# A change to a kernel

A Trainium2 kernel in raw Bass. Each change is traced through the code before it is run; then its result is given, and at the end why.

## The inputs

From the reference program:

~~~python
kernel_name = 'mk_xattn_ffn_d1_seqx_r8_0a059a'
~~~

The reference program's inputs, by name, type and shape:

~~~text
x: float32 [4, 256, 256]
ctx_1024: float32 [4, 256, 128]
L0_xattn_in_proj_w: float32 [256, 128]
L0_xattn_conv_w: float32 [256, 4]
L0_xattn_conv_b: float32 [256]
L0_xattn_x_proj_w: float32 [40, 256]
L0_xattn_dt_proj_w: float32 [256, 8]
L0_xattn_dt_proj_b: float32 [256]
L0_xattn_A_log: float32 [256, 16]
L0_xattn_D: float32 [256]
L0_ffn_Wg: float32 [256, 8]
L0_ffn_w1: float32 [8, 256, 1024]
L0_ffn_w2: float32 [8, 1024, 256]
~~~

## The kernel

This version passes the check below. Parts that the changes do not touch are left out, as marked.

~~~python
from contextlib import ExitStack
import numpy as np
import concourse.bass as bass
from concourse import mybir
F32 = mybir.dt.float32
F32R = mybir.dt.float32r
BF16 = mybir.dt.bfloat16
U32 = mybir.dt.uint32
ALU = mybir.AluOpType
ACT = mybir.ActivationFunctionType
AX = mybir.AxisListType
P = 128
B, L, DM = 4, 256, 256
DC = 128
DI, DS, TAPS, DR = 256, 16, 4, 8
EC = DI // P
T = B * L
TILES = T // P
BT = L // P
NE, TOPK, DFF = 8, 2, 1024
CAP = (5 * T * TOPK // NE + 3) // 4
SLOTS = NE * CAP
ET = (CAP + P - 1) // P
EROWS = [min(P, CAP - t * P) for t in range(ET)]
FC = DFF // P
KC = DM // P
ROW = DM + 2
DROPPED = 8192.0
EPS = 1e-5
CB, DSK, CONVW, ALOG = 0, 1, 2, 2 + TAPS
DTB = ALOG + DS
NCH = DTB + 1
CID, CTRI, CDST = 0, P, 2 * P
CIOTA = CDST + TILES
CBASE = CIOTA + NE
CEND = CBASE + BT * NE
NCONST = CEND + BT * NE
BC = 2 * DS
XPC = 2 * BC
WP = 4
FP = FC // WP
PAIRS = DS // 2
STEPS = B * PAIRS
DRING = 4
CASTS = 2
HRING = 3
SUMS = 2
SLOTS_DA = 2
W1_LATER = 4
EXP_SET = "natural_log_exp_and_others"
YBANK, CBANK, BBANK, WBANK, DABANK = 0, 1, 2, 3, 4
V0BANK = DABANK + 2
XBANK = [CBANK] + [BBANK] * (B - 1)
TOPAT, PLACEAT, PICKAT, SLOTAT = 2 * BT * NE, 4 * BT * NE, 6 * BT * NE, 10 * BT * NE
FAR = 8192.0
HALVED = (0, 1, 3, 9, 17) + tuple(PAIRS * b + p for b in range(1, B) for p in (0, 5)) + (28, 30, 31)
def halves(g):
    return sum(1 for n in HALVED if n <= g)
def c_bank(g):
    return WBANK if g == STEPS - 1 else CBANK
def cols(b):
    return slice(b * L, (b + 1) * L)
def tiles_range(b):
    return range(b * BT, (b + 1) * BT)
def tiles_of(b):
    return slice(b * BT, (b + 1) * BT)
def build(nc, x, ctx_t, inproj_t, xproj_t, dt_small, conv_w, chan, wg, w1, w2, consts, slot_numbers, sel,
          out):
    xe_dram = nc.dram_tensor("expert_rows", [SLOTS, ROW], F32, kind="Internal").ap()
    b_dram = nc.dram_tensor("b_rows", [B, DS, L], F32, kind="Internal").ap()
    with ExitStack() as ctx:
        def alloc(stack, name, shape, dt=F32):
            return stack.enter_context(nc.sbuf_tensor(name, shape, dt))
        def sb(name, shape, dt=F32):
            return alloc(ctx, name, shape, dt)
        cst = sb("cst", [P, NCONST])
        ident = cst[:, CID:CID + P]
        ch = sb("ch", [P, EC, NCH])
        x1 = sb("x1", [P, TILES, DM])
        wgs = sb("wgs", [P, KC, NE])
        w1raw = sb("w1raw", [P, KC, DFF])
        w2raw = sb("w2raw", [P, FC, DM])
        w1hi = sb("w1hi", [P, KC, DFF], F32R)
        w1lo = sb("w1lo", [P, KC, DFF], F32R)
        anegs = sb("anegs", [P, EC, DS])
        tri = sb("tri", [P, P], BF16)
        ones = sb("ones", [P, P], BF16)
# ... lines 88 to 110 left out
        sloti = sb("sloti", [P, TILES, TOPK], U32)
        gates = sb("gates", [P, NE * ET, 1])
        dst = sb("dst", [P, NE * ET, 1], U32)
        xe = sb("xe", [P, ET, ROW])
        xrow = sb("xrow", [P, TILES, TOPK, ROW])
        meta0 = sb("meta0", [P, ET, 2])
        numbers = sb("numbers", [P, CAP])
        takes = sb("takes", [P, BT, CAP], F32R)
# ... lines 119 to 121 left out
        def sm(name, shape, dt=F32):
            return alloc(scan_mem, name, shape, dt)
# ... lines 124 to 155 left out
        eot = sb("eot", [P, KC, CAP])
        eo = sb("eo", [P, ET, DM])
        so_far = sb("so_far", [P, ET, DM])
        ps = ctx.enter_context(nc.psum_tensor("ps", [P, 8, 2 * L], F32))
        y = ps[:, YBANK, :].rearrange("p (t e) -> p t e", e=DI)
        def by_chunk(bank):
            return ps[:, bank, :].rearrange("p (c t) -> p c t", c=EC)
        def places(b):
            bank = DABANK if b == B - 1 else BBANK
            return ps[:, bank, 0:BT * NE].rearrange("p (t e) -> p t e", e=NE)
        def decays(r):
            return ps[:, DABANK + 2 * r:DABANK + 2 * r + 2, :]
        s = {n: ctx.enter_context(nc.semaphore(n)) for n in (
# ... lines 169 to 176 left out
            "w1hi_done w1lo_done w2hi_done w2lo_done xet_psum xthi_done xtlo_done meta_done "
            "h_psum hthi_done htlo_done o_psum o_done r_psum last_psum so_far_set so_far_in0 so_far_in1 so_far_in2 r_done res_out x1_out dve_step").split()}
        block = ctx.enter_context(nc.Block())
        @block.sync
        def _(sp):
# ... lines 182 to 191 left out
            def spread_b(b):
                sp.wait_ge(s["brow_done"], b + 1)
                sp.dma_start(b_dram[b], brow[0:DS, :]).then_inc(s["brow_out"], 16)
                sp.wait_ge(s["brow_out"], 16 * (b + 1))
                if b >= 2:
                    sp.wait_ge(s["dbu_done"], PAIRS * (b - 1) - 1)
                for name, n0, n1 in (("b_lo_in", 0 if b else 2 * CASTS, PAIRS), ("b_hi_in", PAIRS, DS)):
                    sp.dma_start(bsb[b % 2][:, n0:n1, :], b_dram[b:b + 1, n0:n1, :].to_broadcast([P, n1 - n0, L])
                                 ).then_inc(s[name], 16)
            def x1_to_out(b):
                sp.wait_ge(s["x1_done"], b + 1)
                sp.dma_start(out[cols(b)].rearrange("(t p) d -> p t d", p=P), x1[:, tiles_of(b), :]
                             ).then_inc(s["x1_out"], 16)
            spread_b(0)
            sp.wait_ge(s["fill_made"], 1)
            sp.dma_start(xe_dram.rearrange("(t p) r -> p t r", p=P),
                         fill[:, None, :].to_broadcast([P, SLOTS // P, ROW])).then_inc(s["xe_filled"], 16)
            spread_b(1)
            spread_b(2)
# ... lines 211 to 218 left out
            def rows_in(e):
                sp.dma_start(xe[:, 0:2, :], xe_dram[e * CAP:e * CAP + 2 * P].rearrange("(t p) r -> p t r", p=P)).then_inc(s["xe_in"], 16)
                sp.dma_start(xe[0:EROWS[2], 2, :], xe_dram[e * CAP + 2 * P:(e + 1) * CAP]).then_inc(s["xe_in"], 16)
            sp.wait_ge(s["scattered0"], 16 * (B - 1) * BT * TOPK)
            rows_in(0)
            x1_to_out(3)
            def w1_load(e):
                sp.wait_ge(s["w1hi_done"], WP * e)
                sp.wait_ge(s["w1lo_done"], WP * e)
                sp.dma_start(w1raw[:], w1[e]).then_inc(s["w1_in"], 16)
            w1_load(1)
            for e in range(1, NE):
                if e == 1:
# ... lines 232 to 234 left out
                    sp.dma_start(meta0[:, 0:2, :], xe_dram[0:2 * P, DM:ROW].rearrange("(t p) r -> p t r", p=P)
                                 ).then_inc(s["meta_in"], 16)
                    sp.dma_start(meta0[0:EROWS[2], 2, :], xe_dram[2 * P:CAP, DM:ROW]
                                 ).then_inc(s["meta_in"], 16)
                if e > 1:
# ... lines 240 to 247 left out
            sp.wait_ge(s["x1_out"], 16 * B)
            sp.wait_ge(s["res_out"], 16 * NE * ET)
        @block.gpsimd
        def _(pool):
# ... lines 252 to 256 left out
            def z_rstd(n, tiles):
                pool.wait_ge(s["z_stats"], n)
                nc.gpsimd.tensor_scalar(vz[:, tiles], mvz[:, tiles, 1], EPS, None, ALU.add).then_inc(s["z_var"], 1)
                pool.wait_ge(s["z_var"], n)
                nc.gpsimd.tensor_tensor(rz[:, tiles], vz[:, tiles], nhalf[:, tiles], ALU.pow
                                        ).then_inc(s["z_rstd"], 1)
                pool.wait_ge(s["z_rstd"], n)
                nc.gpsimd.tensor_tensor(pmz[:, tiles], mvz[:, tiles, 0], rz[:, tiles], ALU.mult
                                        ).then_inc(s["z_mean"], 1)
                pool.wait_ge(s["z_mean"], n)
                nc.gpsimd.tensor_scalar(nmz[:, tiles], pmz[:, tiles], -1.0, None, ALU.mult
                                        ).then_inc(s["z_scale"], 1)
            pool.wait_ge(s["inp_in"], 16)
            pool.wait_ge(s["cw_in"], 16)
            nc.gpsimd.tensor_tensor(cwb[:], cwb[:], inps[:, None, :].to_broadcast([P, TAPS, DI]), ALU.mult
                                    ).then_inc(s["cw_done"], 1)
            pool.wait_ge(s["a_exp"], 1)
            nc.gpsimd.tensor_scalar(anegs[:], anegs[:], -1.0, None, ALU.mult).then_inc(s["a_neg"], 1)
            pool.wait_ge(s["small_in"], 32)
            z_rstd(1, tiles_of(0))
            nc.gpsimd.tensor_copy(tri[:], cst[:, CTRI:CTRI + P])
            nc.gpsimd.tensor_copy(xrow[:, :, :, DM + 1], cst[:, CDST:CDST + TILES, None].to_broadcast([P, TILES, TOPK])
                                  ).then_inc(s["const_done"], 1)
            def drive(j):
# ... lines 281 to 288 left out
                nc.gpsimd.tensor_tensor(
                    dbu[j % DRING][:], du[:, :, None, cols(b)].to_broadcast([P, EC, 2, L]),
                    bsb[b % 2][:, None, 2 * p:2 * p + 2, :].to_broadcast([P, EC, 2, L]), ALU.mult
                ).then_inc(s["dbu_done"], 1)
            def softplus_d(b):
                pool.wait_ge(s["sp_exp"], b + 1)
                nc.gpsimd.tensor_scalar(spd, spe, 1.0, -1.0, ALU.add, ALU.add).then_inc(s["sp_d"], 1)
            def softplus_w(b):
                pool.wait_ge(s["sp_t"], b + 1)
                pool.wait_ge(s["sp_d"], b + 1)
                nc.gpsimd.tensor_tensor(spt, spt, spd, ALU.subtract).then_inc(s["sp_w"], 1)
            def softplus_delta(b):
                pool.wait_ge(s["sp_ln"], b + 1)
                pool.wait_ge(s["sp_w"], b + 1)
                nc.gpsimd.tensor_tensor(delta[:, :, cols(b)], spl, spt, ALU.add).then_inc(s["delta_done"], EC)
            def delta_u(b):
                pool.wait_ge(s["delta_done"], EC * (b + 1))
                nc.gpsimd.tensor_tensor(du[:, :, cols(b)], delta[:, :, cols(b)], u[:, :, cols(b)], ALU.mult
                                        ).then_inc(s["du_done"], 1)
            def add_x(b):
                pool.wait_ge(s["gate_done"], b + 1)
                nc.gpsimd.tensor_tensor(x1[:, tiles_of(b), :], x1[:, tiles_of(b), :], xnat[:, tiles_of(b), :], ALU.add
                                        ).then_inc(s["x1_done"], 1)
            def row_rstd(b):
                pool.wait_ge(s["ln_var"], b + 1)
                nc.gpsimd.tensor_scalar(vx[:, tiles_of(b)], mvx[:, tiles_of(b), 1], EPS, None, ALU.add
                                        ).then_inc(s["ln_eps"], 1)
                pool.wait_ge(s["ln_eps"], b + 1)
                nc.gpsimd.tensor_tensor(rx[:, tiles_of(b)], vx[:, tiles_of(b)], nhalf[:, tiles_of(b)], ALU.pow
                                        ).then_inc(s["ln_rstd"], 1)
            def send(j):
                b = j // BT
                pool.wait_ge(s["gates_done"], b + 1)
                pool.wait_ge(s["slots_done"], b + 1)
                pool.wait_ge(s["xn_done"], j + 1)
                for k in range(TOPK):
                    nc.gpsimd.indirect_dma_start(
                        xe_dram, bass.IndirectOffsetOnAxis(ap=sloti[:, j, k:k + 1], axis=0),
                        xrow[:, j, k, :], None, bounds_check=SLOTS - 1, oob_is_err=False
                    ).then_inc(s["scattered0"], 16)
            for j in range(1, STEPS):
# ... lines 330 to 334 left out
                if b >= 0 and b + 1 < B:
                    if p == 3:
                        softplus_d(b + 1)
                        if b == 0:
                            z_rstd(2, slice(BT, TILES))
                        softplus_w(b + 1)
                    if p == 4:
# ... lines 342 to 350 left out
            for m in range(WP // 2):
                fs = slice(m * FP * P, (m + 1) * FP * P)
                pool.wait_ge(s["w1hi_done"], m + 1)
                nc.gpsimd.tensor_tensor(w1lo[:, :, fs], w1raw[:, :, fs], w1hi[:, :, fs].bitcast(F32),
                                        ALU.subtract).then_inc(s["w1lo_done"], 1)
            for j in tiles_range(B - 2):
                send(j)
            pool.wait_ge(s["ln_eps"], B)
            nc.gpsimd.tensor_tensor(rx[:, tiles_of(B - 1)], vx[:, tiles_of(B - 1)], nhalf[:, tiles_of(B - 1)], ALU.pow
                                    ).then_inc(s["ln_rstd"], 1)
            pool.wait_ge(s["ln_rstd"], B)
            pool.wait_ge(s["mean_neg"], 1)
            nc.gpsimd.tensor_tensor(nmx[:, tiles_of(B - 1)], pmx[:], rx[:, tiles_of(B - 1)], ALU.mult
                                    ).then_inc(s["ln_scale"], 1)
            for j in tiles_range(B - 1)[1:]:
                nc.gpsimd.tensor_scalar(xrow[:, j, 0, 0:DM], x1[:, j, :], mvx[:, j, 0:1], rx[:, j:j + 1],
                                        ALU.subtract, ALU.mult).then_inc(s["row_done1"], 1)
            nc.gpsimd.tensor_scalar(nrx[:, tiles_of(B - 1)], rx[:, tiles_of(B - 1)], -1.0, None, ALU.mult
                                    ).then_inc(s["ln_neg"], 1)
            pool.wait_ge(s["ln_neg"], B)
            pool.wait_ge(s["oh_done"], B)
            nc.gpsimd.tensor_tensor(ntop[:, tiles_of(B - 1)], top[:, tiles_of(B - 1), 0], nrx[:, tiles_of(B - 1)], ALU.mult
                                    ).then_inc(s["top_bias"], 1)
            pool.wait_ge(s["xe_in"], 32)
            pool.wait_ge(s["weights_sum"], B)
            for j in tiles_range(B - 1):
                ins = nc.gpsimd.tensor_scalar(xrow[:, j, :, DM], etop[:, j, 0:TOPK], rsum[:, j:j + 1], None, ALU.mult)
            ins.then_inc(s["gates_done"], 1)
            pool.wait_ge(s["gates_done"], B)
            pool.wait_ge(s["slots_done"], B)
            for k in range(TOPK):
                for t in range(BT):
                    j = (B - 1) * BT + t
                    if k:
                        pool.wait_ge(s["xn_done"], j + 1)
                    else:
                        pool.wait_ge(s[f"row_done{t}"], 1)
                    nc.gpsimd.indirect_dma_start(
                        xe_dram, bass.IndirectOffsetOnAxis(ap=sloti[:, j, k:k + 1], axis=0),
                        xrow[:, j, k, :], None, bounds_check=SLOTS - 1, oob_is_err=False
                    ).then_inc(s["scattered1"], 16)
            def low_w2(e, m):
                fs = slice(m * FP, (m + 1) * FP)
                pool.wait_ge(s["w2hi_done"], WP * e + m + 1)
                nc.gpsimd.tensor_tensor(w2lo[:, fs, :], w2raw[:, fs, :], w2hi[:, fs, :].bitcast(F32),
                                        ALU.subtract).then_inc(s["w2lo_done"], 1)
            def fetch(e):
                pool.wait_ge(s["meta_done"], 2 * (e + 1 if e else 2))
                if e >= 1:
                    pool.wait_ge(s["res_out"], 16 * ET * e)
                for t in range(ET):
                    nc.gpsimd.indirect_dma_start(
                        so_far[0:EROWS[t], t, :], None, out,
                        bass.IndirectOffsetOnAxis(ap=dst[0:EROWS[t], e * ET + t, :], axis=0),
                        bounds_check=T - 1, oob_is_err=False).then_inc(s[f"so_far_in{t}"], 16)
            def send_results(e):
                for t in range(ET):
                    pool.wait_ge(s["r_done"], ET * e + t + 1)
                    nc.gpsimd.indirect_dma_start(
                        out, bass.IndirectOffsetOnAxis(ap=dst[0:EROWS[t], e * ET + t, :], axis=0),
                        eo[0:EROWS[t], t, :], None, bounds_check=T - 1, oob_is_err=False
                    ).then_inc(s["res_out"], 16)
            pool.wait_ge(s["xthi_done"], KC)
            nc.gpsimd.memset(so_far[:], 0.0).then_inc(s["so_far_set"], 1)
            pool.wait_ge(s["so_far_set"], 1)
            pool.wait_ge(s["x1_out"], 16 * B)
            for e in range(NE):
                pool.wait_ge(s["w2_in"], 16 * (e + 1))
                if e == 0:
                    pool.wait_ge(s["w2lo_done"], WP // 2)
                if e == NE - 1:
                    send_results(e - 1)
                else:
                    for m in range(0 if e else WP // 2, WP):
                        low_w2(e, m)
                        if m == WP - 2 and e >= 1:
                            send_results(e - 1)
                fetch(e)
            send_results(NE - 1)
        @block.scalar
        def _(act):
            act.dma_start(inps[:], inproj_t).then_inc(s["inp_in"], 16)
            act.dma_start(ch[:], chan).then_inc(s["ch_in"], 16)
            act.dma_start(dts[:], dt_small).then_inc(s["dts_in"], 16)
            act.dma_start(cwb[:], conv_w[None, :, :].to_broadcast([P, TAPS, DI])).then_inc(s["cw_in"], 16)
            nc.scalar.preload_act_table(ACT.Silu)
            def z_silu(tiles, scaled):
                act.wait_ge(s["z_scale"], scaled)
                for j in tiles:
                    ins = nc.scalar.activation(zs[:, j, :], xnat[:, j, :], ACT.Silu,
                                               bias=nmz[:, j:j + 1], scale=rz[:, j:j + 1])
                ins.then_inc(s["zs_done"], 1)
            def u_silu(b, bank):
                act.wait_ge(s["conv_psum"], b)
                for c in range(EC):
                    nc.scalar.activation(u[:, c, cols(b)], by_chunk(bank)[:, c, :], ACT.Silu,
                                         bias=ch[:, c, CB:CB + 1]).then_inc(s["u_done"], 1)
            def hi_rows(b):
                nc.scalar.activation(stack[:, cols(b)], ps[0:XPC, XBANK[b], 0:L], ACT.Copy).then_inc(s["hi_done"], 1)
            def b_rows(b):
                act.wait_ge(s["xp_psum"], b + 1)
                if b:
                    act.wait_ge(s["brow_out"], 16 * b)
                nc.scalar.activation(brow[0:DS, :], ps[0:DS, XBANK[b], 0:L], ACT.Copy).then_inc(s["brow_done"], 1)
            def decay_exps(b, bank):
                act.wait_ge(s["v_psum"], b + 1)
                if b:
                    act.wait_ge(s["delta_done"], EC * b)
                    nc.scalar.activation(spe, by_chunk(bank), ACT.Abs).then_inc(s["sp_abs"], 1)
                else:
                    for c in range(EC):
                        nc.scalar.activation(spe[:, c, :], ps[:, bank + c, 0:L], ACT.Abs,
                                             bias=ch[:, c, DTB:DTB + 1]).then_inc(s["sp_abs"], 1)
                act.wait_ge(s["sp_abs"], EC + b)
                nc.scalar.activation(spe, spe, ACT.Exp, scale=-1.0).then_inc(s["sp_exp"], 1)
            def logs(b):
                act.wait_ge(s["sp_exp"], b + 1)
                nc.scalar.activation(spl, spe, ACT.Ln, bias=1.0).then_inc(s["sp_ln"], 1)
            def z_turned(b):
                act.wait_ge(s["zt_psum"], b + 1)
                nc.scalar.activation(zst[:, tiles_of(b), :], ps[:, WBANK, :].rearrange("p (j d) -> p j d", j=BT),
                                     ACT.Copy).then_inc(s["zt_done"], 1)
            def b_copy(j, bank):
                act.wait_ge(s["b_psum"], j + 1)
                nc.scalar.activation(bsb[0][:, 2 * j:2 * j + 2, :], by_chunk(bank), ACT.Copy
                                     ).then_inc(s["b_done"], 1)
# ... lines 477 to 491 left out
            def x1_turned(b):
                act.wait_ge(s["xt_psum"], b + 1)
                if b:
                    act.wait_ge(s["lg_psum"], b)
                nc.scalar.activation(xnt[:], by_chunk(BBANK), ACT.Copy).then_inc(s["xt_done"], 1)
            def normalise(j):
                act.wait_ge(s["ln_scale"], j // BT + 1)
                nc.scalar.activation(xrow[:, j, :, 0:DM],
                                     x1[:, j:j + 1, :].to_broadcast([P, TOPK, DM]), ACT.Identity,
                                     bias=nmx[:, j:j + 1], scale=rx[:, j:j + 1]).then_inc(s["xn_done"], 1)
            def row_scales(b):
                act.wait_ge(s["ln_rstd"], b + 1)
                nc.scalar.activation(nrx[:, tiles_of(b)], rx[:, tiles_of(b)], ACT.Copy, scale=-1.0
                                     ).then_inc(s["ln_neg"], 1)
                act.wait_ge(s["ln_neg"], b + 1)
                for j in range(b * BT, (b + 1) * BT):
                    ins = nc.scalar.activation(nmx[:, j:j + 1], mvx[:, j, 0:1], ACT.Copy, scale=nrx[:, j:j + 1])
                ins.then_inc(s["ln_scale"], 1)
            def top_exp(b):
                if b < B - 1:
                    act.wait_ge(s["oh_done"], b + 1)
                    for j in range(b * BT, (b + 1) * BT):
                        ins = nc.scalar.activation(ntop[:, j:j + 1], top[:, j, 0:1], ACT.Copy, scale=nrx[:, j:j + 1])
                    ins.then_inc(s["top_bias"], 1)
                act.wait_ge(s["top_bias"], b + 1)
                for j in range(b * BT, (b + 1) * BT):
                    ins = nc.scalar.activation(etop[:, j, :], top[:, j, :], ACT.Exp, bias=ntop[:, j:j + 1],
                                               scale=rx[:, j:j + 1])
                ins.then_inc(s["top_exp"], 1)
            def weigh(b):
                act.wait_ge(s["weights_sum"], b + 1)
                act.wait_ge(s["const_done"], 1)
                for j in tiles_range(b):
                    ins = nc.scalar.activation(xrow[:, j, :, DM], etop[:, j, 0:TOPK], ACT.Copy,
                                               scale=rsum[:, j:j + 1])
                ins.then_inc(s["gates_done"], 1)
            def split_w1(e, m):
                fs = slice(m * FP * P, (m + 1) * FP * P)
                act.wait_ge(s["w1_in"], 16 * (e + 1))
                act.wait_ge(s["h_psum"], FC * e)
                nc.scalar.activation(w1hi[:, :, fs], w1raw[:, :, fs], ACT.Copy
                                     ).then_inc(s["w1hi_done"], 1)
            def split_w2(e, m):
                fs = slice(m * FP, (m + 1) * FP)
                act.wait_ge(s["w2_in"], 16 * (e + 1))
                act.wait_ge(s["o_psum"], e)
                nc.scalar.activation(w2hi[:, fs, :], w2raw[:, fs, :], ACT.Copy).then_inc(s["w2hi_done"], 1)
# ... lines 539 to 560 left out
            def skip_rows(b):
                act.wait_ge(s["u_done"], EC * (b + 1))
                if b:
                    act.wait_ge(s["opened"], b)
                for c in range(EC):
                    ins = nc.scalar.activation(skip[:, c, :], u[:, c, cols(b)], ACT.Copy,
                                               scale=ch[:, c, DSK:DSK + 1])
                ins.then_inc(s["skip_done"], 1)
            skip_rows(0)
            def silu_pieces(b, bank, tiles, scaled):
                nc.scalar.preload_act_table(ACT.Silu)
                u_silu(b, bank)
                z_silu(tiles, scaled)
                nc.scalar.preload_act_table_set(EXP_SET)
# ... lines 575 to 624 left out
            def second_row(j):
                nc.scalar.activation(xrow[:, j, 1, 0:DM], x1[:, j, :], ACT.Identity,
                                     bias=nmx[:, j:j + 1], scale=rx[:, j:j + 1]).then_inc(s["xn_done"], 1)
            def rows_hi(e):
                act.wait_ge(s["xet_psum"], e + KC)
                nc.scalar.activation(xthi[:, :, bass.ds(e * CAP, CAP)], ps[:, 6:8, 0:CAP], ACT.Copy
                                     ).then_inc(s["xthi_done"], 1)
            def hidden_hi(e, f):
                act.wait_ge(s["h_psum"], e * FC + f + 1)
                nc.scalar.activation(hthi[:, f, :], ps[:, f % 4, 0:CAP], ACT.Relu).then_inc(s["hthi_done"], 1)
# ... lines 635 to 658 left out
        def _(pe):
            pe.wait_ge(s["ones_made"], 1)
            def keep_clock(n, bank):
                for _ in range(n):
                    nc.tensor.matmul(ps[:, bank, 0:P], onesf[:], onesf[:], start=True, stop=True)
            def x_proj(b, c, bank):
                return nc.tensor.matmul(ps[0:XPC, bank, 0:L], xps[:, c, :], u[:, c, cols(b)],
                                        start=(c == 0), stop=(c == EC - 1))
            def dt_bias(bank):
                for c in range(EC):
                    for t in range(BT):
                        nc.tensor.matmul(by_chunk(bank)[:, c, t * P:(t + 1) * P], dtb[:, c * P:(c + 1) * P], ident,
                                         start=(c == 0 and t == 0), stop=False, is_transpose=True,
                                         skip_group_check=True)
            def dt_part(b, k, bank):
                for c in range(EC):
                    ins = nc.tensor.matmul(by_chunk(bank)[:, c, :], wdt[:, k, c * P:(c + 1) * P],
                                           u[:, k, cols(b)], start=False, stop=(k == EC - 1),
                                           skip_group_check=True)
                return ins
            def first_dt(k):
                for c in range(EC):
                    ins = nc.tensor.matmul(ps[:, V0BANK + c, 0:L], wdt[:, k, c * P:(c + 1) * P], u[:, k, cols(0)],
                                           start=(k == 0), stop=(k == EC - 1))
                return ins
            def conv(b, c, bank):
                acc = by_chunk(bank)[:, c, :]
                for k in range(TAPS):
                    ins = nc.tensor.matmul(acc[:, k:L], cwb[:, TAPS - 1 - k, c * P:(c + 1) * P],
                                           ctxs[:, b * L:(b + 1) * L - k], start=(c == 0 and k == 0),
                                           stop=(k == TAPS - 1), skip_group_check=True)
                if c == EC - 1:
                    ins.then_inc(s["conv_psum"], 1)
            def z_turn(b):
                for n in range(2 * BT):
                    j, c = 2 * b + n // 2, n % 2
                    ins = nc.tensor.transpose(
                        ps[:, WBANK, n * P:(n + 1) * P],
                        zs[:, 2 * b + c, (j % 2) * P:(j % 2 + 1) * P], ident)
                ins.then_inc(s["zt_psum"], 1)
            def b_cast(j, bank):
                for i in range(2):
                    n = 2 * j + i
                    for c in range(EC):
                        ins = nc.tensor.matmul(ps[:, bank, i * L:(i + 1) * L], xps[:, c, n:n + 1].to_broadcast([P, P]),
                                               u[:, c, cols(0)], start=(i == 0 and c == 0), stop=(c == EC - 1),
                                               skip_group_check=True)
                ins.then_inc(s["b_psum"], 1)
            def c_cast(g):
                b, p = divmod(g, PAIRS)
                pe.wait_ge(s["stack_done"], b + 1)
                if g == STEPS - 1:
                    pe.wait_ge(s["zt_done"], B)
                elif g:
                    pe.wait_ge(s["mult_done"], g)
                for i in range(2):
                    n = DS + 2 * p + i
                    ins = nc.tensor.matmul(ps[:, c_bank(g), i * L:(i + 1) * L], sels[:, n:n + 1].to_broadcast([XPC, P]),
                                           stack[:, cols(b)], start=(i == 0), stop=True, skip_group_check=True)
                ins.then_inc(s["c_psum"], 1)
            def open_sums(b):
                pe.wait_ge(s["skip_done"], b + 1)
                for t in range(BT):
                    for c in range(EC):
                        ins = nc.tensor.matmul(y[:, t, c * P:(c + 1) * P], skip[:, c, t * P:(t + 1) * P], ident,
                                               start=(t == 0 and c == 0), stop=False, is_transpose=True,
                                               skip_group_check=True)
                ins.then_inc(s["opened"], 1)
# ... lines 727 to 739 left out
            def add_zeros(n):
                for i in range(n):
                    nc.tensor.matmul(y[:, i % BT, 0:P], fill[:, 0:P], onesf[:], start=False, stop=False,
                                     skip_group_check=True)
            def turn(rows, first, last):
                for c in range(KC):
                    for t in range(BT):
                        ins = nc.tensor.matmul(
                            ps[:, BBANK, (2 * c + t) * P:(2 * c + t + 1) * P],
                            rows[:, t, c * P:(c + 1) * P], ident, start=(first and c == 0 and t == 0), stop=last,
                            is_transpose=True, skip_group_check=True)
                return ins
            def turn_x1(b):
                pe.wait_ge(s["x1_done"], b + 1)
                turn(x1[:, tiles_of(b), :], True, True).then_inc(s["xt_psum"], 1)
            def logits(b):
                pe.wait_ge(s["wg_done"], 1)
                pe.wait_ge(s["xt_done"], b + 1)
                for t in range(BT):
                    for c in range(KC):
                        ins = nc.tensor.matmul(ps[:, BBANK, t * NE:(t + 1) * NE],
                                               xnt[:, c, t * P:(t + 1) * P], wgs[:, c, :],
                                               start=(t == 0 and c == 0), stop=(c == KC - 1),
                                               skip_group_check=True)
                ins.then_inc(s["lg_psum"], 1)
            def counts_so_far(b):
                before = places(b)
                nc.tensor.matmul(before, onesf[0:1, :], cst[0:1, CBASE:CBASE + BT * NE].rearrange("p (t e) -> p t e", e=NE),
                                 start=True, stop=False, skip_group_check=True)
                for k in range(TOPK):
                    for j in range(b * BT):
                        nc.tensor.matmul(before, ones[:], oh[:, j:j + 1, k, :].to_broadcast([P, BT, NE]),
                                         start=False, stop=False, skip_group_check=True)
            def counts(b):
                pe.wait_ge(s["oh_done"], b + 1)
                before = places(b)
                if b < B - 1:
                    counts_so_far(b)
                for k in range(TOPK):
                    last = nc.tensor.matmul(before, tri[:], oh[:, tiles_of(b), k, :], start=False, stop=False,
                                            skip_group_check=True)
                    for t in range(1, BT):
                        last = nc.tensor.matmul(before[:, t:BT, :], ones[:], oh[:, b * BT:(b + 1) * BT - t, k, :],
                                                start=False, stop=False, skip_group_check=True)
                last.then_inc(s["pos_psum"], 1)
# ... lines 785 to 802 left out
            def project(b, bank):
                for c in range(EC):
                    ins = x_proj(b, c, bank)
                ins.then_inc(s["xp_psum"], 1)
# ... lines 807 to 888 left out
            def place_rows(c):
                for t in range(ET):
                    nc.tensor.matmul(ps[:, 6 + c, t * P:(t + 1) * P],
                                     xe[:, t, c * P:(c + 1) * P], ident, start=(t == 0), stop=False,
                                     is_transpose=True, skip_group_check=True)
# ... lines 894 to 907 left out
            def split_mm(out_, hi_a, lo_a, hi_b, lo_b, start, stop):
                nc.tensor.matmul(out_, hi_a, hi_b, start=start, stop=False)
                nc.tensor.matmul(out_, hi_a, lo_b, start=False, stop=False)
                return nc.tensor.matmul(out_, lo_a, hi_b, start=False, stop=stop)
            def turn_rows(e):
                pe.wait_ge(s["xe_in"], 32 * (e + 1))
                for c in range(KC):
                    for t in range(ET):
                        ins = nc.tensor.transpose(ps[:, 6 + c, t * P:(t + 1) * P], xe[:, t, c * P:(c + 1) * P], ident)
                ins.then_inc(s["xet_psum"], 1)
            def turn_results(e):
                for t in range(ET):
                    for c in range(KC):
                        ins = nc.tensor.transpose(
                            ps[0:EROWS[t], 6 + t // 2, (t % 2) * DM + c * P:(t % 2) * DM + (c + 1) * P],
                            eot[:, c, t * P:t * P + EROWS[t]], ident)
                return ins
            def expert(e, first, last):
                slots = bass.ds(e * CAP, CAP)
                def hidden_part(f, c):
                    fs = slice(f * P, (f + 1) * P)
                    return split_mm(ps[:, f % 4, 0:CAP], w1hi[:, c, fs], w1lo[:, c, fs],
                                    xthi[:, c, slots], xtlo[:, c, slots], c == 0, c == KC - 1)
# ... lines 931 to 964 left out
                if not last and not first:
                    pe.wait_ge(s["r_done"], ET * e)
                    turn_rows(e + 1)
                def out_part(f, c):
                    cs = slice(c * P, (c + 1) * P)
                    return split_mm(ps[:, 4 + c, 0:CAP], w2hi[:, f, cs], w2lo[:, f, cs],
                                    hthi[:, f, :], htlo[:, f, :], f == 0, f == FC - 1)
                def last_part(f, t):
                    rows = slice(t * P, t * P + EROWS[t])
                    return split_mm(ps[0:EROWS[t], 4 + t, 0:DM], hthi[:, f, rows], htlo[:, f, rows],
                                    w2hi[:, f, :], w2lo[:, f, :], f == 0, f == FC - 1)
                for t in range(ET if last else 1):
                    if last and t == ET - 1:
                        pe.wait_ge(s["r_done"], ET * e)
                    for f in range(FC):
                        if first and f == 6:
# ... lines 981 to 992 left out
            def take(part, t, c, last):
                return nc.tensor.matmul(ps[:, 6 + c, 0:CAP], part[:, t, c * P:(c + 1) * P], takes[:, t, :],
                                        start=False, stop=last, skip_group_check=True)
# ... lines 996 to 1013 left out
        def _(dve):
            linked = [0]
            def link(ins):
                linked[0] += 1
                ins.then_inc(s["dve_step"], 1)
                dve.wait_ge(s["dve_step"], linked[0])
            def open_slot(r):
                nc.vector.memset(decays(r).rearrange("p b (n t) -> p b n t", t=L)[:, :, :, 0:1], 0.0
                                 ).then_inc(s["scan_done"], 1)
            def z_stats(tiles):
                for j in tiles:
                    ins = nc.vector.bn_stats(stats[:, j, :], xnat[:, j, :])
                return ins
            def z_variance(tiles, ins):
                link(ins)
                for j in tiles:
                    ins = nc.vector.bn_aggr(mvz[:, j, :], stats[:, j, :])
                ins.then_inc(s["z_stats"], 1)
            def lo_rows(b):
                dve.wait_ge(s["hi_done"], b + 1)
                dve.wait_ge(s["brow_done"], b + 1)
                nc.vector.tensor_tensor(stack[BC:2 * BC, cols(b)], ps[BC:2 * BC, XBANK[b], 0:L],
                                        stack[BC:2 * BC, cols(b)].bitcast(F32), ALU.subtract
                                        ).then_inc(s["stack_done"], 1)
            def softplus_t(b, bank):
                dve.wait_ge(s["sp_exp"], b + 1)
                if b:
                    dve.wait_ge(s["delta_done"], EC * b)
                nc.vector.scalar_tensor_tensor(out=spt, in0=by_chunk(bank), scalar=0.0, in1=spe,
                                               op0=ALU.max, op1=ALU.add).then_inc(s["sp_t"], 1)
            open_slot(0)
            nc.vector.memset(xe[EROWS[2]:P, 2, :], 0.0).then_inc(s["xe_zeroed"], 1)
            dve.wait_ge(s["ch_in"], 16)
            for k, c, steps in ((0, 0, 0), (1, 0, 1), (0, 1, 0), (2, 0, 2), (1, 1, 3), (3, 0, 4), (2, 1, 5), (3, 1, 6)):
# ... lines 1048 to 1061 left out
            for c in range(EC):
                dve.wait_ge(s["sp_abs"], c + 1)
                nc.vector.tensor_scalar(spt[:, c, :], ps[:, V0BANK + c, 0:L], ch[:, c, DTB:DTB + 1], 0.0,
                                        ALU.add, ALU.max).then_inc(s["sp_relu"], 1)
            dve.wait_ge(s["sp_exp"], 1)
            nc.vector.tensor_scalar(spd, spe, 1.0, -1.0, ALU.add, ALU.add).then_inc(s["sp_d"], 1)
            dve.wait_ge(s["sp_relu"], EC)
            nc.vector.tensor_tensor(spt, spt, spe, ALU.add).then_inc(s["sp_t"], 1)
            dve.wait_ge(s["sp_d"], 1)
            dve.wait_ge(s["sp_t"], 1)
# ... lines 1072 to 1084 left out
            nc.vector.tensor_tensor(
                dbu[0][:], du[:, :, None, cols(0)].to_broadcast([P, EC, 2, L]),
                bsb[0][:, None, 0:2, :].to_broadcast([P, EC, 2, L]), ALU.mult).then_inc(s["first_dbu"], 1)
            def scan(g):
                if g:
# ... lines 1090 to 1094 left out
                if g not in HALVED:
                    dve.wait_ge(s["da_done"], EC * (g + 1))
                    nc.vector.tensor_tensor_scan(h[g % HRING][:].rearrange("p c n t -> p (c n t)"),
                                                 decays(g % SLOTS_DA).rearrange("p c t -> p (c t)"),
                                                 dbu[g % DRING][:].rearrange("p c n t -> p (c n t)"), 0.0,
                                                 ALU.mult, ALU.add).then_inc(s["scan_done"], 1)
                    return
                for c in range(EC):
                    dve.wait_ge(s["da_done"], EC * g + c + 1)
                    nc.vector.tensor_tensor_scan(h[g % HRING][:, c].rearrange("p n t -> p (n t)"),
                                                 decays(g % SLOTS_DA)[:, c, :],
                                                 dbu[g % DRING][:, c].rearrange("p n t -> p (n t)"), 0.0,
                                                 ALU.mult, ALU.add).then_inc(s["scan_done" if c else "half_done"], 1)
            def mult(g):
                dve.wait_ge(s["scan_done"], SLOTS_DA + g + 1)
                dve.wait_ge(s["c_psum"], g + 1)
                if g >= SUMS:
                    dve.wait_ge(s["ysum_done"], g - SUMS + 1)
                if g < STEPS - 1:
                    nc.vector.tensor_tensor(hc[g % SUMS][:].rearrange("p c n t -> p c (n t)"),
                                            h[g % HRING][:].rearrange("p c n t -> p c (n t)"),
                                            ps[:, c_bank(g):c_bank(g) + 1, :].to_broadcast([P, EC, 2 * L]),
                                            ALU.mult).then_inc(s["mult_done"], 1)
                else:
                    for c in range(EC):
# ... lines 1120 to 1123 left out
            def gate_y(b):
                dve.wait_ge(s["zt_done"], b + 1)
                dve.wait_ge(s["ysum_done"], PAIRS * (b + 1))
                rows = (zst if b == B - 1 else x1)[:, tiles_of(b), :]
                nc.vector.tensor_tensor(rows, y[:], zst[:, tiles_of(b), :], ALU.mult).then_inc(s["gate_done"], 1)
            def row_stats(b):
                dve.wait_ge(s["x1_done"], b + 1)
                for j in range(b * BT, (b + 1) * BT):
                    ins = nc.vector.bn_stats(stats[:, j, :], x1[:, j, :])
                return ins
            def variance(b, ins):
                link(ins)
                for j in range(b * BT, (b + 1) * BT):
                    ins = nc.vector.bn_aggr(mvx[:, j, :], stats[:, j, :])
                ins.then_inc(s["ln_var"], 1)
            def choose(b):
# ... lines 1140 to 1142 left out
                def lg(j):
                    return ps[:, BBANK, (j % BT) * NE:(j % BT + 1) * NE]
# ... lines 1145 to 1151 left out
                nc.vector.tensor_tensor(
                    oh[:, tiles, :, :],
                    cst[:, None, None, CIOTA:CIOTA + NE].to_broadcast([P, BT, TOPK, NE]),
                    topi[:, :, 0:TOPK, None].to_broadcast([P, BT, TOPK, NE]), ALU.is_equal
                ).then_inc(s["oh_done"], 1)
            def find_key(b):
                dve.wait_ge(s["oh_done"], b + 1)
                link(nc.vector.tensor_tensor(none0[:], oh[:, tiles_of(b), 0, 0], oh[:, tiles_of(b), 1, 0], ALU.add))
                link(nc.vector.tensor_scalar(none0[:], none0[:], -FAR, FAR, ALU.mult, ALU.add))
                dve.wait_ge(s["pos_psum"], b + 1)
                at = places(b)
                link(nc.vector.tensor_tensor(key[:], at[:, :, 0], none0[:], ALU.add))
                dve.wait_ge(s["numbers_in"], 16)
                for t in range(BT):
                    nc.vector.tensor_scalar(takes[:, t, :], numbers[:], key[:, t:t + 1], None, ALU.is_equal
                                            ).then_inc(s["takes_done"], 1)
                for t in range(BT):
# ... lines 1169 to 1171 left out
            def place(b):
# ... lines 1173 to 1180 left out
                link(nc.vector.scalar_tensor_tensor(out=place_of, in0=over[:], scalar=DROPPED, in1=at,
                                                    op0=ALU.mult, op1=ALU.add))
                link(nc.vector.tensor_tensor(picked, oh[:, tiles, :, :],
                                             place_of[:, :, None, :].to_broadcast([P, BT, TOPK, NE]), ALU.mult))
                link(nc.vector.tensor_reduce(slot, picked, AX.X, ALU.add))
                nc.vector.tensor_copy(sloti[:, tiles, :], slot).then_inc(s["slots_done"], 1)
            def sum_weights(b):
                tiles = tiles_of(b)
                dve.wait_ge(s["top_exp"], b + 1)
                link(nc.vector.tensor_reduce(rsum[:, tiles], etop[:, tiles, :], AX.X, ALU.add))
                nc.vector.reciprocal(rsum[:, tiles], rsum[:, tiles]).then_inc(s["weights_sum"], 1)
            def low_w1(e, m):
                fs = slice(m * FP * P, (m + 1) * FP * P)
                dve.wait_ge(s["w1hi_done"], WP * e + m + 1)
                nc.vector.tensor_tensor(w1lo[:, :, fs], w1raw[:, :, fs], w1hi[:, :, fs].bitcast(F32),
                                        ALU.subtract).then_inc(s["w1lo_done"], 1)
            scan(0)
            lo_rows(0)
            for g in range(STEPS):
                b, p = divmod(g, PAIRS)
                if g + 1 < STEPS:
                    scan(g + 1)
                mult(g)
                nb = b + 1
                if nb < B:
                    if p == (1 if b else 2):
                        lo_rows(nb)
                if b == 0:
                    if p == 1:
                        dve.wait_ge(s["wg_psum"], 1)
                        nc.vector.scalar_tensor_tensor(
                            out=wgs[:], in0=ps[:, BBANK:BBANK + 1, 0:NE].to_broadcast([P, KC, NE]), scalar=-1.0 / DM,
                            in1=wgs[:], op0=ALU.mult, op1=ALU.add).then_inc(s["wg_done"], 1)
                    if p == 1:
                        dve.wait_ge(s["x_in"], 16)
# ... lines 1216 to 1236 left out
            nc.vector.tensor_tensor(x1[:, tiles_of(last), :], zst[:, tiles_of(last), :], xnat[:, tiles_of(last), :],
                                    ALU.add).then_inc(s["x1_done"], 1)
            variance(last, row_stats(last))
            dve.wait_ge(s["ln_var"], B)
            nc.vector.tensor_scalar(vx[:, tiles_of(last)], mvx[:, tiles_of(last), 1], EPS, None, ALU.add
                                    ).then_inc(s["ln_eps"], 1)
            nc.vector.tensor_scalar(pmx[:], mvx[:, tiles_of(last), 0], -1.0, None, ALU.mult).then_inc(s["mean_neg"], 1)
            choose(last)
            find_key(last)
            place(last)
            sum_weights(last)
            def low_w2(e, m):
                fs = slice(m * FP, (m + 1) * FP)
                dve.wait_ge(s["w2hi_done"], WP * e + m + 1)
                if e or m:
                    dve.wait_ge(s["w2lo_done"], WP * e + m)
                nc.vector.tensor_tensor(w2lo[:, fs, :], w2raw[:, fs, :], w2hi[:, fs, :].bitcast(F32),
                                        ALU.subtract).then_inc(s["w2lo_done"], 1)
            def metas(e, first):
                if first:
                    dve.wait_ge(s["meta_in"], 32)
                else:
                    dve.wait_ge(s["xe_in"], 32 * (e + 1))
                for t0, t1, rows in ((0, 2, P), (2, 3, EROWS[2])):
                    tiles = bass.ds(e * ET + t0, t1 - t0)
                    two = meta0[0:rows, t0:t1, :] if first else xe[0:rows, t0:t1, DM:ROW]
                    nc.vector.tensor_copy(gates[0:rows, tiles, :], two[:, :, 0:1])
                    nc.vector.tensor_copy(dst[0:rows, tiles, :], two[:, :, 1:2]
                                          ).then_inc(s["meta_done"], 1)
            def rows_lo(e):
                slots = bass.ds(e * CAP, CAP)
                dve.wait_ge(s["xthi_done"], e + KC)
                nc.vector.tensor_tensor(xtlo[:, :, slots], ps[:, 6:8, 0:CAP], xthi[:, :, slots].bitcast(F32),
                                        ALU.subtract).then_inc(s["xtlo_done"], 1)
            def hidden_lo(e, f):
                dve.wait_ge(s["hthi_done"], e * FC + f + 1)
                nc.vector.scalar_tensor_tensor(out=htlo[:, f, :], in0=ps[:, f % 4, 0:CAP], scalar=0.0,
                                               in1=hthi[:, f, :].bitcast(F32), op0=ALU.max,
                                               op1=ALU.subtract).then_inc(s["htlo_done"], 1)
            def gated_rows(e):
                dve.wait_ge(s["r_psum"], e + 1)
                for t in range(ET):
                    dve.wait_ge(s[f"so_far_in{t}"], 16 * (e + 1))
                    rows = slice(0, EROWS[t])
                    nc.vector.scalar_tensor_tensor(
                        out=eo[rows, t, :], in0=ps[rows, 6 + t // 2, (t % 2) * DM:(t % 2 + 1) * DM],
                        scalar=gates[rows, bass.ds(e * ET + t, 1), 0], in1=so_far[rows, t, :],
                        op0=ALU.mult, op1=ALU.add).then_inc(s["r_done"], 1)
            def last_rows():
                for t in range(ET):
                    dve.wait_ge(s["last_psum"], t + 1)
                    dve.wait_ge(s[f"so_far_in{t}"], 16 * NE)
                    rows = slice(0, EROWS[t])
                    nc.vector.scalar_tensor_tensor(
                        out=eo[rows, t, :], in0=ps[rows, 4 + t, 0:DM], scalar=gates[rows, (NE - 1) * ET + t:(NE - 1) * ET + t + 1, 0],
                        in1=so_far[rows, t, :], op0=ALU.mult, op1=ALU.add).then_inc(s["r_done"], 1)
            def expert(e, first, last):
                for f in range(FC):
                    hidden_lo(e, f)
                    if first and f < WP // 2:
                        low_w2(0, f)
                    if f == (1 if last else 3) and not first:
                        gated_rows(e - 1)
                    if last and f in (3, 4, 5, 6):
                        low_w2(e, f - 3)
                if not last:
                    for m in range(FP if first else 0):
                        low_w1(1, m)
                    metas(e + 1, False)
                    if first:
                        metas(0, True)
                    rows_lo(e + 1)
                    for m in range(FP if first else 0, WP):
                        low_w1(e + 1, m)
            for c in range(KC):
                dve.wait_ge(s["xthi_done"], c + 1)
                nc.vector.tensor_tensor(xtlo[:, c, 0:CAP], ps[:, 6 + c, 0:CAP], xthi[:, c, 0:CAP].bitcast(F32),
                                        ALU.subtract).then_inc(s["xtlo_done"], 1)
            dve.wait_ge(s["w1lo_done"], WP // 2)
            for m in range(WP // 2, WP):
                low_w1(0, m)
            expert(0, True, False)
            with dve.Fori(1, NE - 1) as e:
                expert(e, False, False)
            expert(NE - 1, False, True)
            last_rows()
def kernel(x, ctx_1024, L0_xattn_in_proj_w, L0_xattn_conv_w, L0_xattn_conv_b, L0_xattn_x_proj_w,
           L0_xattn_dt_proj_w, L0_xattn_dt_proj_b, L0_xattn_A_log, L0_xattn_D, L0_ffn_Wg, L0_ffn_w1,
           L0_ffn_w2):
    from concourse import bacc
    from concourse.bass_utils import run_bass_kernel_spmd
    def by_chunk(a):
        a = np.asarray(a)
        return a.reshape(a.shape[0] // P, P, -1).transpose(1, 0, 2)
    x_proj = np.asarray(L0_xattn_x_proj_w).T
    chan = np.concatenate([np.asarray(a).reshape(DI, -1) for a in (
        L0_xattn_conv_b, L0_xattn_D, L0_xattn_conv_w, L0_xattn_A_log, L0_xattn_dt_proj_b)], axis=1)
    dt_small = np.zeros((DR, 3 * DI), np.float32)
# ... lines 1335 to 1343 left out
    consts[:, CBASE:CEND] = np.tile(CAP * np.arange(NE), BT)
    consts[:, CEND:NCONST] = np.tile(CAP * np.arange(1, NE + 1), BT)
    arrays = {
# ... lines 1347 to 1358 left out
        "sel": np.tile(np.eye(BC, dtype=np.float32), (2, 1)),
# ... lines 1360 to 1362 left out
    for name, a in arrays.items():
        a = np.ascontiguousarray(a)
        feed["in_" + name] = a
        ins[name] = nc.dram_tensor("in_" + name, a.shape, mybir.dt.from_np(a.dtype), kind="ExternalInput").ap()
    out = nc.dram_tensor("out", [T, DM], F32, kind="ExternalOutput").ap()
# ... lines 1368 to 1371 left out
~~~

## The check

Each version is built for the chip and then run in the instruction-level simulator with its race detector on. The run must end, and the outputs must be finite and agree with the reference within bounds. A version can fail by a data race, a semaphore race, a deadlock, NaN or inf, wrong values, a read of memory that it has not written, or a refusal by the build. The simulator fills memory that was never written with NaN and refuses most reads of bytes that still belong to an earlier tile.

## Change 1, to the kernel above

~~~diff
--- before.py
+++ after.py
@@ -39,6 +39,7 @@
 XPC = 2 * BC
 WP = 4
 FP = FC // WP
+ADDED = 2
 PAIRS = DS // 2
 STEPS = B * PAIRS
 DRING = 4
@@ -398,7 +399,7 @@
                 pool.wait_ge(s["meta_done"], 2 * (e + 1 if e else 2))
                 if e >= 1:
                     pool.wait_ge(s["res_out"], 16 * ET * e)
-                for t in range(ET):
+                for t in range(ADDED if e == NE - 1 else 0, ET):
                     nc.gpsimd.indirect_dma_start(
                         so_far[0:EROWS[t], t, :], None, out,
                         bass.IndirectOffsetOnAxis(ap=dst[0:EROWS[t], e * ET + t, :], axis=0),
@@ -408,7 +409,8 @@
                     pool.wait_ge(s["r_done"], ET * e + t + 1)
                     nc.gpsimd.indirect_dma_start(
                         out, bass.IndirectOffsetOnAxis(ap=dst[0:EROWS[t], e * ET + t, :], axis=0),
-                        eo[0:EROWS[t], t, :], None, bounds_check=T - 1, oob_is_err=False
+                        eo[0:EROWS[t], t, :], None, bounds_check=T - 1, oob_is_err=False,
+                        compute_op=ALU.add if e == NE - 1 and t < ADDED else ALU.bypass
                     ).then_inc(s["res_out"], 16)
             pool.wait_ge(s["xthi_done"], KC)
             nc.gpsimd.memset(so_far[:], 0.0).then_inc(s["so_far_set"], 1)
@@ -1285,8 +1287,13 @@
             def last_rows():
                 for t in range(ET):
                     dve.wait_ge(s["last_psum"], t + 1)
+                    rows = slice(0, EROWS[t])
+                    if t < ADDED:
+                        nc.vector.tensor_scalar(
+                            eo[rows, t, :], ps[rows, 4 + t, 0:DM], gates[rows, (NE - 1) * ET + t:(NE - 1) * ET + t + 1, 0],
+                            None, ALU.mult).then_inc(s["r_done"], 1)
+                        continue
                     dve.wait_ge(s[f"so_far_in{t}"], 16 * NE)
-                    rows = slice(0, EROWS[t])
                     nc.vector.scalar_tensor_tensor(
                         out=eo[rows, t, :], in0=ps[rows, 4 + t, 0:DM], scalar=gates[rows, (NE - 1) * ET + t:(NE - 1) * ET + t + 1, 0],
                         in1=so_far[rows, t, :], op0=ALU.mult, op1=ALU.add).then_inc(s["r_done"], 1)
~~~

### Trace

1. Hunks in order.
 - `ADDED = 2`: a constant.
 - `fetch`: for e = NE-1 = 7 the gather loop runs over t = 2 only.
 - `send_results`: for e = 7 and t = 0, 1 the scatter to `out` adds instead of overwriting.
 - `last_rows`: t = 0, 1 write `eo[rows, t, :]` as `ps` bank 4+t times the gate, with no `so_far` operand and no `so_far_in{t}` wait; t = 2 keeps the old form.

2. Sizes. CAP = (1280 + 3) // 4 = 320, ET = 3, EROWS = [128, 128, 64]. `range(ADDED if e == NE - 1 else 0, ET)` gives 0, 1, 2 for e = 0 to 6 and only 2 for e = 7. Each of `so_far_in0` and `so_far_in1` ends at 16·7 = 112, and `so_far_in2` at 128.

3. Does any wait now starve? `gated_rows(e)` waits for 16·(e+1) with e up to 6, so at most 112, which is met. `last_rows` waits for 128 only on `so_far_in2`, which is met. `r_done` still rises three times, to 24. `res_out` still receives 3 increments of 16 per expert, 384 in all, matching the SP's `16 * NE * ET`. No deadlock arises from these counts.

4. Is the arithmetic kept? The old row was gate·ps + so_far, stored. The new one stores gate·ps in `eo` and adds it to `out` during the DMA. `fetch(7)` still executes `pool.wait_ge(s["res_out"], 16 * ET * e)`, 336, before `send_results(7)` on the same sequencer, so expert 6's writes to `out` have landed. Within one expert a token should own one slot because its two choices are different experts, so destination rows should not repeat; unfilled slots are meant to fall to the bounds check. The values are as intended.

5. Are the operands legal? The Trainium skill's DMA page ties accumulation to the GpSimd queue, and this DMA is issued there, fp32 to fp32. `tensor_scalar` reads one PSUM tensor with a [P, 1] gate and writes fp32 to SBUF. `gates` for expert 7 were set by `metas(7, False)` on the same engine, in the loop's final trip. The builder's acceptance of `compute_op` is not shown; nothing printed speaks against it.

6. Can the accumulating scatters of t = 0, 1 meet the t = 2 gather of `out`? The earlier code too could have a gather in flight beside a scatter of another tile, and the rows belong to different tokens. Distinct rows mean no shared bytes, under the uniqueness in step 4.

7. What did the removed wait carry besides `so_far`? `eo` is a single buffer, `[P, ET, DM]`, with no ring over experts. The scatters of expert 6 in `send_results(6)` read `eo[0:128, 0, :]` and `eo[0:128, 1, :]`. Who orders expert 7's DVE writes of those bytes after those reads?
 - Before: DVE waited for `so_far_in0` at 128; that increment came from a gather issued after the Pool passed `res_out` ≥ 336, which follows completion of expert 6's scatters.
 - Now: t = 0 and t = 1 wait only for `last_psum`, t + 1.

8. Does another path carry that order? `last_psum` comes from the PE. Its printed wait, `pe.wait_ge(s["r_done"], ET * e)`, is 21, and it shows that DVE made expert 6's rows, not that the DMAs read them. It also applies only to t = ET-1.

9. The other late DVE waits in expert 7 are `hthi_done`, `w2hi_done` and `w2lo_done`. The Pool's last `w2lo_done` increment is from `low_w2(6, 3)`, before `send_results(6)`. After `res_out` reaches 336 and before DVE writes t = 0 and 1, the Pool signals only through the t = 2 gather's `so_far_in2`, which DVE waits on after it has written t = 0 and 1.

10. A concrete trip. In `expert(7)`, DVE runs `gated_rows(6)` at f = 1 and `r_done` reaches 21. The Pool issues the three scatters reading `eo`. DVE finishes hidden parts 2 to 7, sees `last_psum` ≥ 1 and overwrites `eo[:, 0, :]`; nothing printed makes it wait for the scatter's completion. The Trainium skill's DMA page says the ordering available is the completion semaphore. Tile 2 remains ordered by `so_far_in2` ≥ 128.

11. Left-out PE, SP and expert lines could hold a further `res_out` wait, but none printed does. Sums, counts and operands close. Several microseconds of matmuls probably separate read and write in time, so values may come out right; the missing order itself stays. Forecast: the race detector reports the DVE write of `eo` tile 0 against expert 6's scatter reading it.

Verdict before the run: it fails with a data race (chance of passing: 9 in 100).

### Result

The version failed with a data race.

~~~text
RaceCondition: Single-core race (core 0)
WRITE(eo) without proper synchronization with prior op READ(eo) that updates res_out to 304, but this WRITE only waited on res_out >= 288. The prior op is SDMA packets on SWDGE queue 0 (qPoolDynamic) engines 0,1,2,3,4,5,6,7,8,9,10,11,12,13,14,15 (#55 on engine 0).
Prior Instruction I-688 :  PL DMACopy out=[dt.float32@out_set:[[256, 1024], [1, 256]]] in=[dt.float32@eo_set:[[768, 128], [1, 256]], dt.uint32@dst_set+18:[[24, 128], [1, 1]], R[Pool_val_1023_686]] queue=qPoolDynamic mode=Copy oob_is_err=False cce_op=AluOpType.bypass single_packet=False ant_dge_precooked=False  update:S[res_out]+=16
Current Instruction I-3319 : DVE TensorScalarPtr wait:S[last_psum]>=1 out=[dt.float32@eo_set:[[768, 128], [1, 256]]] in=[dt.float32@ps_set+2048:[[4096, 128], [1, 256]], dt.float32@gates_set+21:[[24, 128], [1, 1]]] op0=AluOpType.mult reverse0=False op1=AluOpType.bypass reverse1=False apply_transpose=False is_tensor_scalar_addr=False is_scalar_tensor_tensor=False is_tensor_tensor_scan=False negate_second_output=False  update:S[r_done]++1
~~~

## Trying a fix

Step 7 found this, and step 10 its trip. I-3319 is the `last_rows` write of `eo` tile 0; I-688 is expert 6's tile 0 scatter, taking `res_out` from 288 to 304. The repair must make DVE wait for 336, since 304 could mix three scatters' increments.

~~~diff
--- before.py
+++ after.py
@@ -1286,4 +1286,5 @@
                         op0=ALU.mult, op1=ALU.add).then_inc(s["r_done"], 1)
             def last_rows():
+                dve.wait_ge(s["res_out"], 16 * ET * (NE - 1))
                 for t in range(ET):
                     dve.wait_ge(s["last_psum"], t + 1)
~~~

At 336 all three scatters of expert 6 have completed, so both unguarded `eo` writes are ordered. Expert 7's scatters need `r_done` at 22 or more, which follows this wait, so their increments are safe and no cycle arises: `send_results(6)` needs only 21. The remaining risk is a hidden report on `out`, where the tile 1 accumulate follows tile 0's writes unawaited. Their rows should be distinct, and unawaited scatters passed before. Chance of passing: 85 in 100.

The patched version passed the check.

The run confirms that a wait for `res_out` at 336 orders both writes, with no deadlock and no report on `out`; the patched version was not run on a chip. It cures the fault and keeps the change. Tile 0's write again waits for all three scatters, as it did before the change. "The repair must make DVE wait for 336" is too strong: a separate buffer for expert 7's first two tiles would also do.

## Why change 1 failed

The rule is the DMA page's in the Trainium skill: completion semaphores order DMA. Before the change, `so_far_in0` and `so_far_in1` at `16 * NE` carried that completion to DVE, through gathers issued behind the Pool's wait on `res_out`. On a chip the missing order is equally real, since DVE could overwrite rows still being read; whether the time between hides it is not run.

The trace in hindsight. The forecast before the first run was right, and steps 7 to 9 decided it. Recounted: `so_far_in0` ends at 112 and `so_far_in2` at 128; `res_out` ends at 384, `r_done` goes from 21 to 24; all hold. Step 5 left the builder's acceptance of `compute_op` open; the failing version was built and simulated, and the patched version passed with it. Step 4's unique rows rest partly on `choose` and `place`, partly left out; the run gave no report or wrong value against them. Step 11 noted that left-out lines might hold a further wait; the message shows none that covers this write.

To carry over. When a change removes a wait, list every access that the wait ordered, also of buffers it was not written for, here the single `eo` still being read by the previous expert's scatters.
